# A change to a kernel

A Trainium2 kernel in raw Bass. Each change is traced through the code before it is run; then its result is given, and at the end why.

## The inputs

From the reference program:

~~~python
kernel_name = 'mk_prb_d1_jaxref_r8_18aa20'
~~~

The reference program's inputs, by name, type and shape:

~~~text
L0_attn_x: float32 [2, 1024, 256]
L0_attn_wq_down: float32 [256, 192]
L0_attn_wq_nope: float32 [192, 2048]
L0_attn_wq_rope: float32 [192, 1024]
L0_attn_wkv_down: float32 [256, 64]
L0_attn_wv_up: float32 [64, 3072]
L0_attn_wk_nope: float32 [64, 2048]
L0_attn_wk_rope: float32 [64, 1024]
L0_attn_wo: float32 [3072, 256]
L0_ffn_gate_w: float32 [32, 256]
L0_ffn_w_gate_proj: float32 [32, 96, 256]
L0_ffn_w_up_proj: float32 [32, 96, 256]
L0_ffn_w_down_proj: float32 [32, 256, 96]
~~~

## The kernel

This version passes the check below. Parts that the changes do not touch are left out, as marked.

~~~python
import numpy as np
import concourse.bass as bass
import concourse.mybir as mybir
from contextlib import ExitStack
F32 = mybir.dt.float32
F32R = mybir.dt.float32r
BF16 = mybir.dt.bfloat16
ALU = mybir.AluOpType
ACT = mybir.ActivationFunctionType
AXX = mybir.AxisListType.X
B, T, C = 2, 1024, 256
N = B * T
# ... lines 13 to 15 left out
E, I, TOPK = 32, 96, 8
P = 128
NT = N // P
CH = 512
NCH = N // CH
TPC = CH // P
# ... lines 22 to 24 left out
MASKED = -float(2 ** 120)
IT = E * I // P
PAIRSWAP = [x ^ 1 for x in range(32)]
def ge(engine, semaphore, value):
    if not isinstance(value, int) or value > 0:
# ... lines 30 to 35 stand in the diff
        ident = keep["ident"]
        x, xn, wl, wkg, stats, mv, var, std, rinv, tmp = tensors(nc, ctx, [
            ("x", [P, NT, C], F32), ("xn", [P, NT, C], F32),
            ("wl", [P, 2, 3 * P], F32), ("wkg", [P, 2, KVR + E], F32),
            ("stats", [P, NT, 6], F32), ("mv", [P, NT, 2], F32), ("var", [P, NT], F32), ("std", [P, NT], F32),
            ("rinv", [P, NT], F32), ("rtmp", [P, NT], F32)])
        xT, = tensors(nc, ctx, [("xT", [P, 2, N], F32)])
        ps_t = [[ctx.enter_context(nc.psum_tensor(f"ps_t{h}{k}", [P, CH], F32)) for k in range(2)] for h in range(2)]
        ps_l = [ctx.enter_context(nc.psum_tensor(f"ps_l{k}", [P, CH], F32)) for k in range(3)]
# ... lines 45 to 51 stand in the diff
        hi_copied, lo_done, ahead_loaded, xT_stored = sem("hi_copied"), sem("lo_done"), sem("ahead_loaded"), sem("xT_stored")
        block = ctx.enter_context(nc.Block())
        xv = d["x"].rearrange("(n p) c -> p n c", p=P)
        @block.sync
# ... lines 56 to 61 stand in the diff
            sp.dma_start(keep["raw_b"][:, :], d["b"][0]).then_inc(ahead_loaded, 16)
            for g in range(NCH):
                sp.wait_ge(xT_ready, 2 * (g + 1))
                sp.dma_start(d["xT"][:, :, g * CH:(g + 1) * CH], xT[:, :, g * CH:(g + 1) * CH]).then_inc(xT_stored, 16)
            sp.wait_ge(xT_stored, 16 * NCH)
            sp.wait_ge(ahead_loaded, 16 * 6)
        @block.vector
        def _(dve):
            def normalise(g):
                tiles = range(g * TPC, (g + 1) * TPC)
                q = slice(g * TPC, (g + 1) * TPC)
                dve.wait_ge(x_loaded[g], 16)
                for t in tiles:
                    nc.vector.bn_stats(stats[:, t, :], x[:, t, :]).then_inc(stats_done, 1)
                dve.wait_ge(stats_done, TPC * (g + 1))
                for t in tiles:
                    nc.vector.bn_aggr(mv[:, t, :], stats[:, t, :]).then_inc(aggregated, 1)
                dve.wait_ge(aggregated, TPC * (g + 1))
                nc.vector.tensor_scalar(var[:, q], mv[:, q, 1], EPS, None, ALU.add).then_inc(norm_step, 1)
                dve.wait_ge(std_done, g + 1)
                nc.vector.reciprocal(rinv[:, q], std[:, q]).then_inc(norm_step, 1)
                dve.wait_ge(norm_step, 6 * g + 2)
                nc.vector.tensor_tensor(tmp[:, q], rinv[:, q], rinv[:, q], ALU.mult).then_inc(norm_step, 1)
                dve.wait_ge(norm_step, 6 * g + 3)
                nc.vector.tensor_tensor(tmp[:, q], tmp[:, q], var[:, q], ALU.mult).then_inc(norm_step, 1)
                dve.wait_ge(norm_step, 6 * g + 4)
                nc.vector.tensor_scalar(tmp[:, q], tmp[:, q], -0.5, 1.5, ALU.mult, ALU.add).then_inc(norm_step, 1)
                dve.wait_ge(norm_step, 6 * g + 5)
                nc.vector.tensor_tensor(rinv[:, q], rinv[:, q], tmp[:, q], ALU.mult).then_inc(norm_step, 1)
                dve.wait_ge(norm_step, 6 * g + 6)
                for t in tiles:
                    nc.vector.tensor_scalar(xn[:, t, :], x[:, t, :], mv[:, t, 0:1], rinv[:, t:t + 1],
                                            ALU.subtract, ALU.mult).then_inc(normed, 1)
            def low_parts(g):
# ... lines 96 to 116 stand in the diff
            pool.wait_ge(y_zeroed, 1)
# ... lines 118 to 125 stand in the diff
            def take_xT(g):
                act.wait_ge(transposed, 2 * TPC * (g + 1))
                for k in range(2):
                    nc.scalar.activation(xT[:, k, g * CH:(g + 1) * CH], ps_t[g % 2][k][:, :], ACT.Copy).then_inc(xT_ready, 1)
            root(0)
# ... lines 131 to 133 left out
            for g in range(NCH):
                s = slice(g * CH, (g + 1) * CH)
                if g + 1 < NCH:
                    take_xT(g + 1)
                if g == 0:
# ... lines 139 to 150 stand in the diff
                nc.scalar.activation(keep["logits"][:, g * TPC:(g + 1) * TPC, :], nat[:, :, KVR:KVR + E], ACT.Copy).then_inc(hi_copied, 1)
        @block.tensor
        def _(pe):
            pe.wait_ge(ident_loaded, 16)
            def turn(g):
                ge(pe, xT_ready, 2 * (g - 1))
                for j in range(TPC):
                    t = g * TPC + j
                    pe.wait_ge(normed, t + 1)
                    for k in range(2):
                        nc.tensor.transpose(ps_t[g % 2][k][:, j * P:(j + 1) * P], xn[:, t, k * P:(k + 1) * P], ident[:, :]).then_inc(transposed, 1)
            turn(0)
# ... lines 163 to 184 stand in the diff
    for b in range(B):
        for name in STAGE:
            if (name in ("B", "WA") and b) or (first and b == 0 and name in ("Lp", "Yp0", "Yp1")):
                continue
            got.append((b, name))
    return got
FIRST, LATER = misc_order(True), misc_order(False)
AFTER_FIRST = len(PROLOGUE) + len(FIRST)
def misc(i, b, name):
    if b is None:
        n = PROLOGUE.index(name)
        return n, n % 2
    if isinstance(i, int) and i == 0:
        n = len(PROLOGUE) + FIRST.index((b, name))
        return n, n % 2
    pos = LATER.index((b, name))
    if isinstance(i, int):
        n = AFTER_FIRST + len(LATER) * (i - 1) + pos
        return n, n % 2
    return i * len(LATER) + (AFTER_FIRST - len(LATER) + pos), (AFTER_FIRST + pos) % 2
def misc_predecessor(i, b, name):
    if b is None:
        at = PROLOGUE.index(name) - 2
        return (0, None, PROLOGUE[at]) if at >= 0 else None
    if isinstance(i, int) and i == 0:
        at = FIRST.index((b, name)) - 2
# ... lines 211 to 217 stand in the diff
RING = 3
def ring_of(k):
    r = k - 1 if k < TPC else k - 2
    steps = [s for s in range(STEPS) if s not in (0, TPC)]
    if r >= RING:
# ... lines 223 to 235 left out
assert len(PIECE_AT) == NP
SIDE = {(0, 0): ["QR0"], (0, 1): ["KR0"], (1, 0): ["QR1"], (1, 1): ["KR1"], (2, 0): ["Lp"], (2, 1): ["QL0"], (3, 0): ["QL1"],
        (4, 1): ["L0"], (5, 1): ["Yp0"], (6, 1): ["Yp1"], (7, 0): ["B"], (7, 1): ["WA"], (10, 0): ["Y0"], (10, 1): ["Y1"]}
assert [x for at in sorted(SIDE) for x in SIDE[at]] == STAGE
U = 2 * STEPS
def attend(nc, d, keep):
    ctx = ExitStack()
    with ctx:
# ... lines 244 to 257 stand in the diff
            ("ohi", [P, CH], F32R), ("olo", [P, CH], F32R)])
        nm0, nm1, nm1c = tensors(nc, ctx, [("nm0", [P, 8], F32), ("nm1", [P, 2, 8], F32), ("nm1c", [P, 8], F32)])
        yacc = keep["yacc"]
        bank = lambda name: ctx.enter_context(nc.psum_tensor(name, [P, CH], F32))
        ps_s = [bank(f"ps_s{k}") for k in range(3)]
        ps_m = [bank(f"ps_m{k}") for k in range(2)]
        ps_o = bank("ps_o")
        ps_x = [bank(f"ps_x{k}") for k in range(2)]
        sem = lambda name: ctx.enter_context(nc.semaphore(name))
        a_loaded, b_loaded = sem("a_loaded"), sem("b_loaded")
        route_step, route_exp = sem("route_step"), sem("route_exp")
        scores_ready, exp_done, pv_done = sem("scores_ready"), sem("exp_done"), sem("pv_done")
# ... lines 270 to 282 stand in the diff
            with engine.Fori(1, PAIRS) as i:
                body(i)
        def probs(k, e):
            c, j, off, _ = step_of(k)
            if j == 0:
                return first[:, c, e, off:]
# ... lines 289 to 291 left out
        def consumed(i, b, name):
            s = 0 if b is None else i * 2 + b
            t = 0 if b is None else s + 1
            if name in ("QR0", "KR0", "QR1", "KR1"):
                return rope_in, t * 8 + 2 * (2 * int(name[2]) + (name[0] == "K")) + 2
            if name in ("QL0", "QL1"):
                return latent_lo, t * 4 + 2 * int(name[2]) + 2
            if name == "WA":
                return a_split, (0 if b is None else i + 1) * 4 + 4
            if name == "B":
                return b_split, i * 2 + 2
# ... lines 303 to 306 left out
        def _(sp):
            with sp.Fori(0, PAIRS) as i:
                sp.wait_ge(a_split, i * 4 + 4)
                sp.dma_start(raw_a[:, :], d["a"][i + 1]).then_inc(a_loaded, 16)
                sp.wait_ge(b_split, i * 2 + 2)
                sp.dma_start(raw_b[:, :], d["b"][i + 1]).then_inc(b_loaded, 16)
            sp.wait_ge(a_loaded, 16 * PAIRS)
            sp.wait_ge(b_loaded, 16 * PAIRS)
        @block.tensor
        def _(pe):
            def side(i, b, name, products):
                _, x = misc(i, b, name)
                last = misc_predecessor(i, b, name)
                if last is not None:
                    pe.wait_ge(*consumed(*last))
# ... lines 322 to 336 stand in the diff
                wo = raw_b[:, 256:1280].rearrange("p (e h n) -> p e h n", e=2, h=2)
                def products(out):
                    for e in range(2):
                        for h in range(2):
                            mm = nc.tensor.matmul(out[64 * e:64 * e + 64, 0:C], vt[:, e, h, :], wo[:, e, h, :], start=h == 0, stop=h == 1)
                    return mm
                side(i, b, "B", products)
            def project(i, b, name, p, to_b):
                c = int(name[2])
                s = slice((2 * to_b + c) * CH, (2 * to_b + c + 1) * CH)
                q1h, q1l, q2, kv = (keep[n][:, s] for n in ("q1hi", "q1lo", "q2", "kv"))
                hi, lo = (lhi, llo) if name[:2] == "QL" else (rhi, rlo)
                if name[:2] == "KR":
                    passes = [(rhi[:, 256:384], kv), (rlo[:, 256:384], kv)]
                else:
                    passes = [(hi[:, 0:P], q1h), (hi[:, 0:P], q1l), (hi[:, P:2 * P], q2), (lo[:, P:2 * P], q2), (lo[:, 0:P], q1h)]
                ge(pe, a_split, p * 4 + 4)
                def products(out):
                    for n, (w, x) in enumerate(passes):
                        mm = nc.tensor.matmul(out[:, :], w, x, start=n == 0, stop=n == len(passes) - 1)
                    return mm
                side(i, b, name, products)
            def piece(s, n, b):
                e, t, k0, keys = PIECES[n]
                ge(pe, piece_max, s * NP + n - 1)
# ... lines 362 to 367 left out
                mm = nc.tensor.matmul(out[:, 0:keys], qhi[b][e][:, t * P:(t + 1) * P], khi[b][e][:, k0:k0 + keys],
                                      start=True, stop=not diagonal)
                if diagonal:
                    mm = nc.tensor.matmul(out[:, keys - P:keys], mask16[:, :], ident16[:, :], start=False, stop=True)
                mm.then_inc(piece_ready, 1)
            def scores(s, b, k, e):
# ... lines 374 to 392 left out
                nc.tensor.matmul(out[:, off:], klo[b][e][:, kk], qhi[b][e][:, q], start=False, stop=True).then_inc(scores_ready, 1)
# ... lines 394 to 402 left out
            def row_sums(i, b, name, s, c):
                for e in range(2):
                    pe.wait_ge(*sums(s, c, 7 if c else 3, e))
                def products(out):
                    for e in range(2):
                        mm = nc.tensor.matmul(out[64 * e:64 * e + 64, :], ones[:, 0:64], first[:, c, e, :], start=True, stop=True)
                    return mm
                side(i, b, name, products)
            def project_out(i, b, name, s, c, m):
                pe.wait_ge(b_split, i * 2 + 2 if name[1] != "p" or b else i * 2)
                pe.wait_ge(olo_done, s * 2 + c + 1)
                def products(out):
                    cols = slice(m * P, (m + 1) * P)
                    nc.tensor.matmul(out[:, :], bhi[:, cols], ohi[:, :], start=True, stop=False)
                    nc.tensor.matmul(out[:, :], bhi[:, cols], olo[:, :], start=False, stop=False)
                    return nc.tensor.matmul(out[:, :], blo[:, cols], ohi[:, :], start=False, stop=True)
                side(i, b, name, products)
            def body(i):
                for b in range(B):
# ... lines 422 to 424 left out
                    for k in range(STEPS):
                        def side_work(half):
                            for name in SIDE.get((k, half), ()):
                                if name in ("B", "WA"):
                                    if b == 0:
                                        fold_b(i, b) if name == "B" else fold_a(i, b, i + 1)
# ... lines 431 to 450 left out
                        if k:
                            values(s, b, k - 1)
                        elif earlier:
                            values(s - 1, 1 - b, STEPS - 1)
# ... lines 455 to 464 stand in the diff
            s = 2 * PAIRS - 1
            values(s, 1, STEPS - 1)
            n = AFTER_FIRST + len(LATER) * (PAIRS - 1)
            for e in range(2):
# ... lines 469 to 479 stand in the diff
        @block.scalar
        def _(act):
            def exponent(s, k, e):
                c, j, off, _ = step_of(k)
                u = s * U + 2 * k + e
                act.wait_ge(scores_ready, u + 1)
                if j:
                    _, before = ring_of(k)
                    ge(act, pv_done, s * U + 2 * before + e + 1)
# ... lines 489 to 494 left out
                    ge(act, *sums(sb, cb, jb, e))
                nc.scalar.activation(probs(k, e), ps_s[(2 * k + e) % 3][:, off:], ACT.Exp, scale=SCALE).then_inc(exp_done, 1)
            def first_free(i, b, c):
                if c == 0:
                    if b == 1:
                        act.wait_ge(misc_ready, misc(i, 0, "L0")[0] + 1)
                    elif not isinstance(i, int):
                        act.wait_ge(misc_ready, misc(i, 0, "QR0")[0] - 2)
                elif b == 1 or not isinstance(i, int):
                    act.wait_ge(misc_ready, misc(i, b, "Lp")[0] + 1)
            def latent_hi(i, b, c, to_b):
                n, x = misc(i, b, f"QL{c}")
                act.wait_ge(misc_ready, n + 1)
                cs = slice(c * CH, (c + 1) * CH)
                nc.scalar.activation(qhi[to_b][1][0:64, cs], ps_x[x][0:64, :], ACT.Copy).then_inc(hi_done, 1)
                nc.scalar.activation(qhi[to_b][0][64:P, cs], ps_x[x][64:P, :], ACT.Copy).then_inc(hi_done, 1)
            def rope_hi(s, c, to_b):
                cs = slice(c * CH, (c + 1) * CH)
                for g, to in ((2 * c, qhi), (2 * c + 1, khi)):
                    act.wait_ge(rope_sum, s * 4 + g + 1)
                    nc.scalar.activation(to[to_b][0][0:64, cs], t1[0:64, g, :], ACT.Copy).then_inc(hi_done, 1)
                    nc.scalar.activation(to[to_b][1][64:P, cs], t1[64:P, g, :], ACT.Copy).then_inc(hi_done, 1)
            def shift_matrix(s, c):
# ... lines 518 to 523 left out
                for e in range(2):
                    for t in range(TPC):
                        m = (nm1c if c else nm0)[:, e * TPC + t:e * TPC + t + 1]
                        nc.scalar.activation(shift[:, c, e, t * P:(t + 1) * P], ident[:, :], ACT.Copy, scale=m).then_inc(
                            shift1_done if c else shift0_done, 1)
            def copy_out(s, c):
                act.wait_ge(pv_done, s * U + (U if c else 8))
                ge(act, on_done, s * 2 + c)
                nc.scalar.activation(oe[:, :], ps_o[:, :], ACT.Copy).then_inc(o_copied, 1)
            def out_hi(s, c, last_y):
# ... lines 534 to 536 left out
                nc.scalar.activation(ohi[:, :], on[:, :], ACT.Copy).then_inc(ohi_done, 1)
            def body(i):
                for b in range(B):
                    s = i * 2 + b
                    earlier = b == 1 or not isinstance(i, int)
                    for k in range(STEPS):
# ... lines 543 to 552 left out
                        if k == 3:
                            latent_hi(i, b, 1, 1 - b)
                            rope_hi(s + 1, 0, 1 - b)
                            if earlier:
                                last = misc(i, 0, "Y1")[0] if b else misc(i, 0, "QR0")[0] - 1
# ... lines 558 to 561 left out
                            rope_hi(s + 1, 1, 1 - b)
                        if k == 7:
                            out_hi(s, 0, misc(i, b, "Yp1")[0] if earlier else None)
                        if k == 8:
                            shift_matrix(s + 1, 0)
# ... lines 567 to 574 stand in the diff
                rope_hi(0, c, 0)
            shift_matrix(0, 0)
            pairs_loop(act, body)
            s = 2 * PAIRS - 1
            copy_out(s, 1)
            out_hi(s, 1, AFTER_FIRST + len(LATER) * (PAIRS - 1) - 1)
        @block.vector
        def _(dve):
            def rope_products(i, b, name, g, s):
                n, x = misc(i, b, name)
                c = g // 2
                ge(dve, rope_lo, (s - 1) * 8 + 2 * g + 2)
                dve.wait_ge(misc_ready, n + 1)
                nc.vector.tensor_tensor(t1[:, g, :], ps_x[x][:, :], cosv[:, c * CH:(c + 1) * CH], ALU.mult).then_inc(rope_in, 1)
                nc.vector.stream_shuffle(sh[:, g, :], ps_x[x][:, :], PAIRSWAP).then_inc(rope_in, 1)
            def latent_low(i, b, c, s, to_b):
                _, x = misc(i, b, f"QL{c}")
                cs = slice(c * CH, (c + 1) * CH)
                dve.wait_ge(hi_done, s * 12 + 2 * c + 2)
                nc.vector.tensor_tensor(qlo[to_b][1][0:64, cs], ps_x[x][0:64, :], qhi[to_b][1][0:64, cs].bitcast(F32),
                                        ALU.subtract).then_inc(latent_lo, 1)
                nc.vector.tensor_tensor(qlo[to_b][0][64:P, cs], ps_x[x][64:P, :], qhi[to_b][0][64:P, cs].bitcast(F32),
                                        ALU.subtract).then_inc(latent_lo, 1)
            def split_a(i, b, p):
                n, x = misc(i, b, "WA")
                ge(dve, a_loaded, p * 16)
                nc.vector.tensor_copy(rhi[:, :], raw_a[:, 640:1024]).then_inc(a_split, 1)
                dve.wait_ge(misc_ready, n + 1)
                nc.vector.tensor_copy(lhi[:, :], ps_x[x][:, 0:256]).then_inc(a_split, 1)
                dve.wait_ge(a_split, p * 4 + 2)
                nc.vector.tensor_tensor(rlo[:, :], raw_a[:, 640:1024], rhi[:, :].bitcast(F32), ALU.subtract).then_inc(a_split, 1)
                nc.vector.tensor_tensor(llo[:, :], ps_x[x][:, 0:256], lhi[:, :].bitcast(F32), ALU.subtract).then_inc(a_split, 1)
            def split_b(i, b):
                n, x = misc(i, b, "B")
                dve.wait_ge(misc_ready, n + 1)
                nc.vector.tensor_copy(bhi[:, :], ps_x[x][:, 0:256]).then_inc(b_split, 1)
                dve.wait_ge(b_split, i * 2 + 1)
                nc.vector.tensor_tensor(blo[:, :], ps_x[x][:, 0:256], bhi[:, :].bitcast(F32), ALU.subtract).then_inc(b_split, 1)
# ... lines 613 to 616 left out
            def maximum(s, n):
# ... lines 618 to 624 left out
                to = nm0[:, col:col + 1] if t < TPC else nm1[:, int(k0 > 0), col:col + 1]
                nc.vector.tensor_reduce(out=to, in_=ps_m[n % 2][:, 0:keys], axis=AXX, op=ALU.max, negate=True).then_inc(piece_max, 1)
            def add_probs(s, k):
# ... lines 628 to 633 left out
                nc.vector.tensor_tensor(first[:, c, 0, off:], first[:, c, 0, off:], probs(k, 0), ALU.add).then_inc(sum_dve, 1)
            def normalise(n, x, s, c):
                dve.wait_ge(misc_ready, n + 1)
                ge(dve, on_done, s * 2 + c)
                nc.vector.reciprocal(rec[:, :], ps_x[x][:, :]).then_inc(rec_done, 1)
                dve.wait_ge(rec_done, s * 2 + c + 1)
                dve.wait_ge(o_copied, s * 2 + c + 1)
                ge(dve, olo_done, s * 2 + c)
                nc.vector.tensor_tensor(on[:, :], oe[:, :], rec[:, :], ALU.mult).then_inc(on_done, 1)
            def add_out(n, x, s, b, c, m):
                dve.wait_ge(misc_ready, n + 1)
                ge(dve, y_added, s * 4 + 2 * c + m - 4)
                at = slice(b * T + c * CH, b * T + (c + 1) * CH)
                nc.vector.tensor_tensor(yacc[:, m, at], yacc[:, m, at], ps_x[x][:, :], ALU.add).then_inc(y_added, 1)
# ... lines 648 to 650 left out
            def body(i):
                for b in range(B):
                    s = i * 2 + b
                    earlier = b == 1 or not isinstance(i, int)
                    for k in range(STEPS):
# ... lines 656 to 669 left out
                        for slot in range(4):
# ... lines 671 to 677 left out
                            if k == 10 and slot in (0, 2):
                                add_out(*misc(i, b, f"Y{slot // 2}"), s, b, 0, slot // 2)
                        if k % TPC or k > TPC:
                            add_probs(s, k)
                        if k == 4:
                            normalise(*misc(i, b, "L0"), s, 0)
            def route_choice():
                for t in range(NT):
                    nc.vector.max(top[:, t, :], logits[:, t, :]).then_inc(route_step, 1)
                dve.wait_ge(route_step, NT)
                nc.vector.tensor_tensor(shifted[:, :, :], logits[:, :, :], top[:, :, 0:1].broadcast_to([P, NT, E]),
                                        ALU.subtract).then_inc(route_step, 1)
                for t in range(NT):
                    nc.vector.match_replace(rest[:, t, :], top[:, t, :], logits[:, t, :], MASKED * 64).then_inc(route_step, 1)
            def route_weights():
                dve.wait_ge(route_step, 2 * NT + 1)
                nc.vector.tensor_tensor(rest[:, :, :], rest[:, :, :], logits[:, :, :], ALU.not_equal).then_inc(route_step, 1)
                dve.wait_ge(route_step, 2 * NT + 2)
                dve.wait_ge(route_exp, 1)
                nc.vector.tensor_tensor(rest[:, :, :], rest[:, :, :], shifted[:, :, :], ALU.mult).then_inc(route_step, 1)
                dve.wait_ge(route_step, 2 * NT + 3)
                nc.vector.tensor_reduce(out=total[:, :], in_=rest[:, :, :], axis=AXX, op=ALU.add).then_inc(route_step, 1)
                dve.wait_ge(route_step, 2 * NT + 4)
                nc.vector.reciprocal(total[:, :], total[:, :]).then_inc(route_step, 1)
                dve.wait_ge(route_step, 2 * NT + 5)
                for half in range(2):
# ... lines 704 to 710 stand in the diff
                latent_low(0, None, c, 0, 0)
            for n in range(NP):
                maximum(0, n)
# ... lines 714 to 722 stand in the diff
                c = g // 2
                pool.wait_ge(rope_in, s * 8 + 2 * g + 2)
                nc.gpsimd.tensor_tensor(sh[:, g, :], sh[:, g, :], sinv[:, c * CH:(c + 1) * CH], ALU.mult).then_inc(rope_sin, 1)
                pool.wait_ge(rope_sin, s * 4 + g + 1)
                nc.gpsimd.tensor_tensor(t1[:, g, :], t1[:, g, :], sh[:, g, :], ALU.add).then_inc(rope_sum, 1)
            def rope_low(s, g, to_b, before):
                c = g // 2
                cs = slice(c * CH, (c + 1) * CH)
                hi, lo = (khi, klo) if g % 2 else (qhi, qlo)
# ... lines 732 to 734 left out
                for e, rows in ((0, slice(0, 64)), (1, slice(64, P))):
                    ge(pool, rope_lo, s * 8 + 2 * g + e)
                    nc.gpsimd.tensor_tensor(lo[to_b][e][rows, cs], t1[rows, g, :], hi[to_b][e][rows, cs].bitcast(F32),
                                            ALU.subtract).then_inc(rope_lo, 1)
                pool.wait_ge(rope_lo, s * 8 + 2 * g + 2)
            def add_probs(s, k):
# ... lines 741 to 746 left out
                nc.gpsimd.tensor_tensor(first[:, c, 1, off:], first[:, c, 1, off:], probs(k, 1), ALU.add).then_inc(sum_pool, 1)
            def out_low(s, c):
                pool.wait_ge(ohi_done, s * 2 + c + 1)
                nc.gpsimd.tensor_tensor(olo[:, :], on[:, :], ohi[:, :].bitcast(F32), ALU.subtract).then_inc(olo_done, 1)
# ... lines 751 to 778 left out
ROUND = 1024
UNITS = ROUND // CH
SLOTS = 3
UP_AT, DOWN_AT, SEL_AT, TW = C, 2 * C, 3 * C, 3 * C + P
def mix(nc, d, keep, out):
    ctx = ExitStack()
    with ctx:
        yacc, w2, ident = keep["yacc"], keep["w2"], keep["ident"]
# ... lines 787 to 789 left out
        raw, whi, wlo, gs, hf, hh, hl = tensors(nc, ctx, [
            ("raw", [P, SLOTS, TW], F32), ("whi", [P, SLOTS, TW], F32R), ("wlo", [P, SLOTS, SEL_AT], F32R),
            ("gs", [P, 2, CH], F32), ("hf", [P, 2, CH], F32), ("hh", [P, 2, CH], F32R), ("hl", [P, 2, CH], F32R)])
        bank = lambda name: ctx.enter_context(nc.psum_tensor(name, [P, CH], F32))
        ps_y = [[bank(f"ps_y{m}{c}") for c in range(UNITS)] for m in range(2)]
        ps_g, ps_u, ps_w, ps_t = bank("ps_g"), bank("ps_u"), bank("ps_w"), bank("ps_tr")
        sem = lambda name: ctx.enter_context(nc.semaphore(name))
        x_loaded, res_loaded, w_loaded = sem("xT_loaded"), sem("res_loaded"), [sem(f"w_loaded{q}") for q in range(SLOTS)]
        w_transposed, w_hi, w_lo = sem("w_transposed"), sem("w_hi"), sem("w_lo")
        zeroed, x_hi, x_lo, expert_hi, expert_lo = sem("zeroed"), sem("x_hi"), sem("x_lo"), sem("expert_hi"), sem("expert_lo")
        weights_bcast, gate_ready, up_ready, silu_done, gated, h_done, h_hi, h_lo, down_done = (
            sem("weights_bcast"), sem("gate_ready"), sem("up_ready"), sem("silu_done"), sem("gated"), sem("h_done"),
            sem("h_hi"), sem("h_lo"), sem("down_done"))
        y_summed, y_transposed, y_final, stored = sem("y_summed"), sem("y_transposed"), sem("y_final"), sem("stored")
# ... lines 804 to 806 left out
        ROUNDS = N // ROUND
        TR = ROUND // P
# ... lines 809 to 815 left out
        def _(sp):
# ... lines 817 to 833 left out
            at = (ROUNDS - 1) * TR
# ... lines 835 to 842 left out
        def _(pe):
            for g in range(NCH):
                for j in range(TPC):
                    mm = nc.tensor.transpose(turned(g)[0:2 * E, j * P:(j + 1) * P], w2[:, g * TPC + j, :], ident[:, :])
# ... lines 847 to 849 left out
            def down(r, i, q, c, first):
# ... lines 851 to 853 left out
                for m in range(2):
                    cols = slice(DOWN_AT + m * P, DOWN_AT + (m + 1) * P)
                    nc.tensor.matmul(ps_y[m][c][:, :], whi[:, q, cols], hh[:, c, :], start=first, stop=False, skip_group_check=True)
                    nc.tensor.matmul(ps_y[m][c][:, :], whi[:, q, cols], hl[:, c, :], start=False, stop=False, skip_group_check=True)
                    mm = nc.tensor.matmul(ps_y[m][c][:, :], wlo[:, q, cols], hh[:, c, :], start=False, stop=True, skip_group_check=True)
                mm.then_inc(down_done, 1)
            def turn_back(r):
                for t in range(TR):
# ... lines 862 to 864 left out
                    for m in range(2):
                        mm = nc.tensor.transpose(ps_t[:, (t % 2) * C + m * P:(t % 2) * C + (m + 1) * P],
                                                 yacc[:, m, r * ROUND + t * P:r * ROUND + (t + 1) * P], ident[:, :])
                    mm.then_inc(y_transposed, 1)
            for r in range(ROUNDS):
                pe.wait_ge(x_lo, 2 * r + 2)
                def body(i):
                    for q in range(SLOTS):
                        for c in range(UNITS):
# ... lines 874 to 879 left out
                            for out_ps, w0, done in ((ps_g, 0, gate_ready), (ps_u, UP_AT, up_ready)):
                                if done is up_ready:
                                    ge(pe, h_done, n)
                                for k in range(2):
                                    cols = slice(w0 + k * P, w0 + (k + 1) * P)
                                    nc.tensor.matmul(out_ps[:, :], whi[:, q, cols], xhi[:, k, tokens], start=k == 0, stop=False)
                                    nc.tensor.matmul(out_ps[:, :], whi[:, q, cols], xlo[:, k, tokens], start=False, stop=False)
                                    mm = nc.tensor.matmul(out_ps[:, :], wlo[:, q, cols], xhi[:, k, tokens], start=False, stop=k == 1)
# ... lines 888 to 900 left out
        def _(act):
# ... lines 902 to 914 left out
            for r in range(ROUNDS):
                def body(i):
                    for q in range(SLOTS):
                        for c in range(UNITS):
# ... lines 919 to 925 left out
                            nc.scalar.activation(hh[:, c, :], hf[:, c, :], ACT.Copy).then_inc(h_hi, 1)
# ... lines 927 to 930 left out
        def _(dve):
            def split_x(r):
                for k in range(2):
                    dve.wait_ge(x_hi, 2 * r + k + 1)
                    at = slice(r * ROUND, (r + 1) * ROUND)
                    nc.vector.tensor_tensor(xlo[:, k, at], xtf[:, k, :], xhi[:, k, at].bitcast(F32), ALU.subtract).then_inc(x_lo, 1)
            def split_weights(q, n):
                dve.wait_ge(expert_hi, n + 1)
                nc.vector.tensor_tensor(wlo[:, q, :], raw[:, q, 0:SEL_AT], whi[:, q, 0:SEL_AT].bitcast(F32), ALU.subtract).then_inc(expert_lo, 1)
            def add_residual(r):
                dve.wait_ge(res_loaded, 16)
                for t in range(0, TR, 2):
                    dve.wait_ge(y_transposed, r * TR + t + 2)
                    for h in range(2):
                        n = r * TR + t + h
                        nc.vector.tensor_tensor(yout[:, n, :], xres[:, n, :], ps_t[:, h * C:(h + 1) * C], ALU.add).then_inc(y_final, 1)
            nc.vector.memset(wst[2 * E:P, :].bitcast(F32), 0.0).then_inc(zeroed, 1)
            for g in range(NCH):
                at = slice(g * CH, (g + 1) * CH)
                dve.wait_ge(w_hi, g + 1)
                nc.vector.tensor_tensor(wst[E:2 * E, at], turned(g)[E:2 * E, :], wst[E:2 * E, at].bitcast(F32), ALU.subtract).then_inc(w_lo, 1)
            split_weights(0, 0)
            split_x(0)
            for r in range(ROUNDS):
# ... lines 955 to 972 left out
                for c in range(UNITS):
                    dve.wait_ge(down_done, (r + 1) * UR - (UNITS - 1 - c))
                    for m in range(2):
                        at = slice(r * ROUND + c * CH, r * ROUND + (c + 1) * CH)
                        nc.vector.tensor_tensor(yacc[:, m, at], yacc[:, m, at], ps_y[m][c][:, :], ALU.add).then_inc(y_summed, 1)
            add_residual(ROUNDS - 1)
        @block.gpsimd
        def _(pool):
            for r in range(ROUNDS):
                def body(i):
                    for q in range(SLOTS):
                        for c in range(UNITS):
                            n = i * (SLOTS * UNITS) + (r * UR + q * UNITS + c)
                            pool.wait_ge(h_hi, n + 1)
                            ge(pool, down_done, n - 1)
                            nc.gpsimd.tensor_tensor(hl[:, c, :], hf[:, c, :], hh[:, c, :].bitcast(F32), ALU.subtract).then_inc(h_lo, 1)
                tiles_loop(pool, body)
def build(nc, d, out):
    ctx = ExitStack()
    with ctx:
        keep = {}
        for name, shape, dt in (("ident", [P, P], F32), ("w2", [P, NT, 2 * E], F32), ("yacc", [P, 2, N], F32)):
            keep[name] = ctx.enter_context(nc.sbuf_tensor(name, shape, dt))
# ... lines 996 to 1005 stand in the diff
def laid_out(inputs):
    g = {k: np.asarray(v) for k, v in inputs.items()}
    wqd, wkvd = g["L0_attn_wq_down"], g["L0_attn_wkv_down"]
    wl = np.concatenate([wqd, wqd[:, P:], wkvd, wkvd], axis=1)
    wkg = np.concatenate([wkvd, g["L0_ffn_gate_w"].T], axis=1)
# ... lines 1011 to 1016 left out
    for p in range(PAIRS):
        for e in range(2):
# ... lines 1019 to 1023 left out
            for half in range(2):
                r = slice(h * D + 96 * half, h * D + 96 * half + 96)
                b[p, :, 128 * e + 64 * half:128 * e + 64 * half + 64] = wvu[:, r].T
                b[p, :, 256 + 512 * e + 256 * half:512 + 512 * e + 256 * half] = wo[r, :]
        r = slice(p * P, (p + 1) * P)
# ... lines 1029 to 1061 left out
~~~

## The check

Each version is built for the chip and then run in the instruction-level simulator with its race detector on. The run must end, and the outputs must be finite and agree with the reference within bounds. A version can fail by a data race, a semaphore race, a deadlock, NaN or inf, wrong values, a read of memory that it has not written, or a refusal by the build. The simulator fills memory that was never written with NaN and refuses most reads of bytes that still belong to an earlier tile.

## Change 1, to the kernel above

~~~diff
--- before.py
+++ after.py
@@ -30,6 +30,14 @@
         engine.wait_ge(semaphore, value)
 def tensors(nc, ctx, specs):
     return [ctx.enter_context(nc.sbuf_tensor(name, shape, dt)) for name, shape, dt in specs]
+def fold_nope(nc, raw_a, out):
+    qn = raw_a[:, 0:512].rearrange("p (e n) -> p e n", e=2)
+    kn = raw_a[:, 512:640].rearrange("p (e n) -> p e n", e=2)
+    for part in range(2):
+        for at, e in ((0, 1), (64, 0)):
+            mm = nc.tensor.matmul(out[:, part * P + at:part * P + at + 64], qn[:, e, part * P:(part + 1) * P],
+                                  kn[:, e, :], start=True, stop=True)
+    return mm
 def prepare(nc, d, keep):
     ctx = ExitStack()
     with ctx:
@@ -45,7 +53,7 @@
         ps_n = ctx.enter_context(nc.psum_tensor("ps_n", [P, CH], F32))
         sem = lambda name: ctx.enter_context(nc.semaphore(name))
         x_loaded = [sem(f"x_loaded{g}") for g in range(NCH)]
-        y_zeroed, ident_loaded = sem("y_zeroed"), sem("ident_loaded")
+        y_zeroed, ident_loaded, consts16_done, folded = sem("y_zeroed"), sem("ident_loaded"), sem("consts16_done"), sem("folded")
         weights_loaded, stats_done, aggregated, norm_step = sem("weights_loaded"), sem("stats_done"), sem("aggregated"), sem("norm_step")
         std_done, normed, transposed, xT_ready = sem("std_done"), sem("normed"), sem("transposed"), sem("xT_ready")
         latent_ready, natural_ready = sem("latent_ready"), sem("natural_ready")
@@ -56,6 +64,10 @@
         def _(sp):
             for g in range(NCH):
                 sp.dma_start(x[:, g * TPC:(g + 1) * TPC, :], xv[:, g * TPC:(g + 1) * TPC, :]).then_inc(x_loaded[g], 16)
+                if g == 0:
+                    sp.dma_start(wl[:, :, :], d["wl"]).then_inc(weights_loaded, 16)
+                if g == 1:
+                    sp.dma_start(wkg[:, :, :], d["wkg"]).then_inc(weights_loaded, 16)
             for name, to in (("cos", keep["cosv"]), ("sin", keep["sinv"]), ("ones", keep["ones"]), ("mask", keep["raw_mask"])):
                 sp.dma_start(to[:, :], d[name]).then_inc(ahead_loaded, 16)
             sp.dma_start(keep["raw_a"][:, :], d["a"][0]).then_inc(ahead_loaded, 16)
@@ -96,21 +108,29 @@
                 s = slice(g * CH, (g + 1) * CH)
                 b, c = g // 2, g % 2
                 cs = slice(c * CH, (c + 1) * CH)
-                dve.wait_ge(hi_copied, 7 * g + 3)
-                for lo, ps, hi in (
-                        (keep["q1lo"][:, s], ps_l[0][:, :], keep["q1hi"][:, s]),
-                        (keep["q2"][64:P, s], ps_l[1][64:P, :], keep["q2"][64:P, s])):
+                for count, lo, ps, hi in (
+                        (1, keep["kv"][64:P, s], ps_l[2][64:P, :], keep["kv"][64:P, s]),
+                        (2, keep["klo"][b][0][64:P, cs], ps_l[2][64:P, :], keep["khi"][b][0][64:P, cs]),
+                        (3, keep["klo"][b][1][0:64, cs], ps_l[2][0:64, :], keep["khi"][b][1][0:64, cs]),
+                        (4, keep["q1lo"][:, s], ps_l[0][:, :], keep["q1hi"][:, s]),
+                        (5, keep["q2"][64:P, s], ps_l[1][64:P, :], keep["q2"][64:P, s])):
+                    dve.wait_ge(hi_copied, 7 * g + count)
                     nc.vector.tensor_tensor(lo, ps, hi.bitcast(F32), ALU.subtract).then_inc(lo_done, 1)
-                dve.wait_ge(hi_copied, 7 * g + 5)
-                for lo, ps, hi in (
-                        (keep["klo"][b][0][64:P, cs], ps_l[2][64:P, :], keep["khi"][b][0][64:P, cs]),
-                        (keep["klo"][b][1][0:64, cs], ps_l[2][0:64, :], keep["khi"][b][1][0:64, cs]),
-                        (keep["kv"][64:P, s], ps_l[2][64:P, :], keep["kv"][64:P, s])):
-                    nc.vector.tensor_tensor(lo, ps, hi.bitcast(F32), ALU.subtract).then_inc(lo_done, 1)
+            def split_first_weights():
+                dve.wait_ge(ahead_loaded, 16 * 6)
+                raw = keep["raw_a"][:, 640:1024]
+                nc.vector.tensor_copy(keep["rhi"][:, :], raw).then_inc(keep["a_split"], 1)
+                dve.wait_ge(folded, 1)
+                nc.vector.tensor_copy(keep["lhi"][:, :], ps_t[0][0][:, 0:256]).then_inc(keep["a_split"], 1)
+                dve.wait_ge(keep["a_split"], 2)
+                nc.vector.tensor_tensor(keep["rlo"][:, :], raw, keep["rhi"][:, :].bitcast(F32), ALU.subtract).then_inc(keep["a_split"], 1)
+                nc.vector.tensor_tensor(keep["llo"][:, :], ps_t[0][0][:, 0:256], keep["lhi"][:, :].bitcast(F32), ALU.subtract).then_inc(keep["a_split"], 1)
             for g in range(NCH):
                 normalise(g)
             for g in range(NCH):
                 low_parts(g)
+                if g == 2:
+                    split_first_weights()
         @block.gpsimd
         def _(pool):
             nc.gpsimd.memset(keep["yacc"][:, :, :], 0.0).then_inc(y_zeroed, 1)
@@ -118,8 +138,6 @@
         @block.scalar
         def _(act):
             act.dma_start(ident[:, :], d["ident"]).then_inc(ident_loaded, 16)
-            act.dma_start(wl[:, :, :], d["wl"]).then_inc(weights_loaded, 16)
-            act.dma_start(wkg[:, :, :], d["wkg"]).then_inc(weights_loaded, 16)
             def root(g):
                 act.wait_ge(norm_step, 6 * g + 1)
                 nc.scalar.activation(std[:, g * TPC:(g + 1) * TPC], var[:, g * TPC:(g + 1) * TPC], ACT.Sqrt).then_inc(std_done, 1)
@@ -139,12 +157,19 @@
                     root(3)
                 b, c = g // 2, g % 2
                 cs = slice(c * CH, (c + 1) * CH)
-                act.wait_ge(latent_ready, 3 * (g + 1))
-                nc.scalar.activation(keep["q1hi"][:, s], ps_l[0][:, :], ACT.Copy).then_inc(hi_copied, 1)
-                nc.scalar.activation(keep["q2"][:, s], ps_l[1][:, :], ACT.Copy).then_inc(hi_copied, 1)
+                act.wait_ge(latent_ready, 3 * g + 1)
                 nc.scalar.activation(keep["kv"][:, s], ps_l[2][:, :], ACT.Copy).then_inc(hi_copied, 1)
                 nc.scalar.activation(keep["khi"][b][0][64:P, cs], ps_l[2][64:P, :], ACT.Copy).then_inc(hi_copied, 1)
                 nc.scalar.activation(keep["khi"][b][1][0:64, cs], ps_l[2][0:64, :], ACT.Copy).then_inc(hi_copied, 1)
+                act.wait_ge(latent_ready, 3 * g + 2)
+                nc.scalar.activation(keep["q1hi"][:, s], ps_l[0][:, :], ACT.Copy).then_inc(hi_copied, 1)
+                act.wait_ge(latent_ready, 3 * g + 3)
+                nc.scalar.activation(keep["q2"][:, s], ps_l[1][:, :], ACT.Copy).then_inc(hi_copied, 1)
+                if g == 1:
+                    act.wait_ge(ident_loaded, 16)
+                    act.wait_ge(ahead_loaded, 16 * 6)
+                    for to, of in (("ident16", "ident"), ("ones16", "ones"), ("mask16", "raw_mask")):
+                        nc.scalar.activation(keep[to][:, :], keep[of][:, :], ACT.Copy).then_inc(consts16_done, 1)
                 act.wait_ge(natural_ready, g + 1)
                 nat = ps_n[:, 0:TPC * (KVR + E)].rearrange("p (t n) -> p t n", t=TPC)
                 nc.scalar.activation(keep["kvn"][:, g * TPC:(g + 1) * TPC, :], nat[:, :, 0:KVR], ACT.Copy).then_inc(hi_copied, 1)
@@ -163,22 +188,28 @@
             pe.wait_ge(weights_loaded, 32)
             for g in range(NCH):
                 s = slice(g * CH, (g + 1) * CH)
-                if g + 1 < NCH:
+                if g + 1 < NCH - 1:
                     turn(g + 1)
                 pe.wait_ge(xT_ready, 2 * (g + 1))
-                ge(pe, lo_done, 5 * g)
-                ge(pe, hi_copied, 7 * g)
-                for m in range(3):
+                for m, lows in ((2, 3), (0, 4), (1, 5)):
+                    ge(pe, lo_done, 5 * (g - 1) + lows if g else 0)
+                    ge(pe, hi_copied, 7 * (g - 1) + lows if g else 0)
                     for k in range(2):
                         mm = nc.tensor.matmul(ps_l[m][:, :], wl[:, k, m * P:(m + 1) * P], xT[:, k, s], start=k == 0, stop=k == 1)
                     mm.then_inc(latent_ready, 1)
+                ge(pe, hi_copied, 7 * g)
                 for j in range(TPC):
                     for k in range(2):
                         mm = nc.tensor.matmul(ps_n[:, j * (KVR + E):(j + 1) * (KVR + E)], xT[:, k, (g * TPC + j) * P:(g * TPC + j + 1) * P],
                                               wkg[:, k, :], start=k == 0, stop=k == 1)
                 mm.then_inc(natural_ready, 1)
+                if g == 1:
+                    turn(3)
+                    pe.wait_ge(xT_ready, 6)
+                    pe.wait_ge(ahead_loaded, 16 * 6)
+                    fold_nope(nc, keep["raw_a"], ps_t[0][0]).then_inc(folded, 1)
 STEPS = 12
-PROLOGUE = ["WA", "QR0", "KR0", "QR1", "KR1", "QL0", "QL1"]
+PROLOGUE = ["QR0", "KR0", "QR1", "KR1", "QL0", "QL1"]
 STAGE = ["QR0", "KR0", "QR1", "KR1", "Lp", "QL0", "QL1", "L0", "Yp0", "Yp1", "B", "WA", "Y0", "Y1"]
 def misc_order(first):
     got = []
@@ -211,7 +242,7 @@
         return (0, *FIRST[at]) if at >= 0 else (0, None, PROLOGUE[at])
     at = LATER.index((b, name)) - 2
     return (i, *LATER[at]) if at >= 0 else (i - 1, *LATER[at])
-assert len(LATER) % 2 == 0 and (AFTER_FIRST - len(LATER)) % 2 == 0
+assert len(LATER) % 2 == 0
 def step_of(k):
     c, j = (0, k) if k < TPC else (1, k - TPC)
     return c, j, max(0, j * P - c * CH), j * P >= c * CH
@@ -244,14 +275,12 @@
         khi, klo, kvn = keep["khi"], keep["klo"], keep["kvn"]
         qhi, qlo = ([[ctx.enter_context(nc.sbuf_tensor(f"q{w}{b}{e}", [P, T], F32R)) for e in range(2)] for b in range(B)]
                     for w in ("hi", "lo"))
-        cosv, sinv, ident, ones, raw_mask, raw_a, raw_b = (keep[n] for n in ("cosv", "sinv", "ident", "ones", "raw_mask", "raw_a", "raw_b"))
-        ident16, ones16, mask16, rest, shifted, top, total = tensors(nc, ctx, [
-            ("ident16", [P, P], BF16), ("ones16", [P, P], BF16), ("mask16", [P, P], BF16),
+        cosv, sinv, ident, ones, raw_a, raw_b = (keep[n] for n in ("cosv", "sinv", "ident", "ones", "raw_a", "raw_b"))
+        ident16, ones16, mask16, rhi, rlo, lhi, llo = (keep[n] for n in ("ident16", "ones16", "mask16", "rhi", "rlo", "lhi", "llo"))
+        rest, shifted, top, total = tensors(nc, ctx, [
             ("rest", [P, NT, E], F32), ("shifted", [P, NT, E], F32), ("top", [P, NT, 8], F32), ("total", [P, NT], F32)])
         logits, w2 = keep["logits"], keep["w2"]
-        rhi, rlo, lhi, llo, bhi, blo = tensors(nc, ctx, [
-            ("rhi", [P, 384], F32R), ("rlo", [P, 384], F32R), ("lhi", [P, 256], F32R), ("llo", [P, 256], F32R),
-            ("bhi", [P, 256], F32R), ("blo", [P, 256], F32R)])
+        bhi, blo = tensors(nc, ctx, [("bhi", [P, 256], F32R), ("blo", [P, 256], F32R)])
         t1, sh, first, ring, shift, oe, rec, on, ohi, olo = tensors(nc, ctx, [
             ("t1", [P, 4, CH], F32), ("sh", [P, 4, CH], F32), ("first", [P, 2, 2, CH], F32), ("ring", [P, RING, 2, CH], F32),
             ("shift", [P, 2, 2, CH], BF16), ("oe", [P, CH], F32), ("rec", [P, CH], F32), ("on", [P, CH], F32),
@@ -270,13 +299,12 @@
         misc_ready = sem("misc_ready")
         piece_ready, piece_max, halves_joined = sem("piece_ready"), sem("piece_max"), sem("halves_joined")
         shift0_done, shift1_done = sem("shift0_done"), sem("shift1_done")
-        a_split, b_split = sem("a_split"), sem("b_split")
+        a_split, b_split = keep["a_split"], sem("b_split")
         rope_in, rope_sin, rope_sum = sem("rope_in"), sem("rope_sin"), sem("rope_sum")
         hi_done, latent_lo, rope_lo = sem("hi_done"), sem("latent_lo"), sem("rope_lo")
         sum_pool, sum_dve = sem("sum_pool"), sem("sum_dve")
         o_copied, rec_done, on_done, ohi_done, olo_done, y_added = (sem("o_copied"), sem("rec_done"), sem("on_done"),
                                                                     sem("ohi_done"), sem("olo_done"), sem("y_added"))
-        consts16_done = sem("consts16_done")
         block = ctx.enter_context(nc.Block())
         def pairs_loop(engine, body):
             body(0)
@@ -322,15 +350,7 @@
                 products(ps_x[x]).then_inc(misc_ready, 1)
             def fold_a(i, b, p):
                 ge(pe, a_loaded, p * 16)
-                qn = raw_a[:, 0:512].rearrange("p (e n) -> p e n", e=2)
-                kn = raw_a[:, 512:640].rearrange("p (e n) -> p e n", e=2)
-                def products(out):
-                    for part in range(2):
-                        for at, e in ((0, 1), (64, 0)):
-                            mm = nc.tensor.matmul(out[:, part * P + at:part * P + at + 64], qn[:, e, part * P:(part + 1) * P],
-                                                  kn[:, e, :], start=True, stop=True)
-                    return mm
-                side(i, b, "WA", products)
+                side(i, b, "WA", lambda out: fold_nope(nc, raw_a, out))
             def fold_b(i, b):
                 ge(pe, b_loaded, i * 16)
                 vt = raw_b[:, 0:256].rearrange("p (e h n) -> p e h n", e=2, h=2)
@@ -455,10 +475,8 @@
                         maxima(2)
                         side_work(1)
                         maxima(3)
-            fold_a(0, None, 0)
-            for name in PROLOGUE[1:]:
+            for name in PROLOGUE:
                 project(0, None, name, 0, 0)
-            pe.wait_ge(consts16_done, 3)
             for n in range(NP):
                 piece(0, n, 0)
             pairs_loop(pe, body)
@@ -469,11 +487,11 @@
                 pe.wait_ge(*sums(s, 1, 7, e))
             pe.wait_ge(y_added, s * 4 + 2)
             for e in range(2):
-                mm = nc.tensor.matmul(ps_x[0][64 * e:64 * e + 64, :], ones[:, 0:64], first[:, 1, e, :], start=True, stop=True)
+                mm = nc.tensor.matmul(ps_x[n % 2][64 * e:64 * e + 64, :], ones[:, 0:64], first[:, 1, e, :], start=True, stop=True)
             mm.then_inc(misc_ready, 1)
             pe.wait_ge(olo_done, 2 * s + 2)
             for m in range(2):
-                out, cols = ps_x[1 - m], slice(m * P, (m + 1) * P)
+                out, cols = ps_x[(n + 1 + m) % 2], slice(m * P, (m + 1) * P)
                 nc.tensor.matmul(out[:, :], bhi[:, cols], ohi[:, :], start=True, stop=False)
                 nc.tensor.matmul(out[:, :], bhi[:, cols], olo[:, :], start=False, stop=False)
                 nc.tensor.matmul(out[:, :], blo[:, cols], ohi[:, :], start=False, stop=True).then_inc(misc_ready, 1)
@@ -567,8 +585,6 @@
                         if k == 6 and b == 0 and not earlier:
                             act.wait_ge(route_step, NT + 1)
                             nc.scalar.activation(shifted[:, :, :], shifted[:, :, :], ACT.Exp).then_inc(route_exp, 1)
-            for to, of in ((ident16, ident[:, :]), (ones16, ones[:, :]), (mask16, raw_mask[:, :])):
-                nc.scalar.activation(to[:, :], of, ACT.Copy).then_inc(consts16_done, 1)
             for c in range(2):
                 latent_hi(0, None, c, 0)
             for c in range(2):
@@ -704,7 +720,6 @@
                     nc.vector.tensor_tensor(w2[:, :, half * E:(half + 1) * E], rest[:, :, :],
                                             total[:, :].rearrange("p (n o) -> p n o", o=1).broadcast_to([P, NT, E]),
                                             ALU.mult).then_inc(route_step, 1)
-            split_a(0, None, 0)
             for c in range(2):
                 rope(0, None, c, 0)
             for c in range(2):
@@ -714,9 +729,9 @@
             pairs_loop(dve, body)
             s = 2 * PAIRS - 1
             n = AFTER_FIRST + len(LATER) * (PAIRS - 1)
-            normalise(n, 0, s, 1)
+            normalise(n, n % 2, s, 1)
             for m in range(2):
-                add_out(n + 1 + m, 1 - m, s, 1, 1, m)
+                add_out(n + 1 + m, (n + 1 + m) % 2, s, 1, 1, m)
         @block.gpsimd
         def _(pool):
             def rope_sum_of(s, g):
@@ -996,10 +1011,13 @@
         with ExitStack() as inner:
             for name, shape, dt in (("q1hi", [P, N], F32R), ("q1lo", [P, N], F32R), ("q2", [P, N], F32R), ("kv", [P, N], F32R),
                                     ("kvn", [P, NT, KVR], F32), ("logits", [P, NT, E], F32), ("cosv", [P, T], F32), ("sinv", [P, T], F32),
-                                    ("ones", [P, P], F32), ("raw_mask", [P, P], F32), ("raw_a", [P, 1024], F32), ("raw_b", [96, 1280], F32)):
+                                    ("ones", [P, P], F32), ("raw_mask", [P, P], F32), ("raw_a", [P, 1024], F32), ("raw_b", [96, 1280], F32),
+                                    ("ident16", [P, P], BF16), ("ones16", [P, P], BF16), ("mask16", [P, P], BF16),
+                                    ("rhi", [P, 384], F32R), ("rlo", [P, 384], F32R), ("lhi", [P, 256], F32R), ("llo", [P, 256], F32R)):
                 keep[name] = inner.enter_context(nc.sbuf_tensor(name, shape, dt))
             for w in ("khi", "klo"):
                 keep[w] = [[inner.enter_context(nc.sbuf_tensor(f"{w}{b}{e}", [P, T], F32R)) for e in range(2)] for b in range(B)]
+            keep["a_split"] = inner.enter_context(nc.semaphore("a_split"))
             prepare(nc, d, keep)
             attend(nc, d, keep)
         mix(nc, d, keep, out)
~~~

### Trace

1. Hunks in order.
- `fold_nope` lifts the four WA matmuls out of `fold_a`.
- `prepare` gains semaphores `consts16_done` and `folded`.
- The SP queue takes the `wl` and `wkg` loads from the Activation queue.
- `low_parts` is reordered, with one `hi_copied` wait per item; `split_first_weights` is added on Vector.
- Scalar copies `ps_l[2]` first, then `ps_l[0]`, then `ps_l[1]`, and casts the 16-bit constants at g == 1.
- PE runs m in the order 2, 0, 1 with per-bank waits, moves `turn(3)` and folds into `ps_t[0][0]`.
- PROLOGUE loses "WA" and half of an assert goes.
- `attend` takes `ident16`, `rhi`, `a_split` and others from `keep`; its prologue fold, split and casts go.
- The tail banks become `n % 2`, and `keep` grows.

2. Loads. Does `weights_loaded` still reach 32? SP issues `wl` at g == 0 and `wkg` at g == 1, 16 each, and PE waits for 32, the full count of both. The six `ahead_loaded` transfers are issued before SP's first `xT_ready` wait, so 96 is reachable without PE.

3. PE latent loop. For g = 0 the thresholds are 0. For g = 1 they are 3, 4, 5 on both `lo_done` and `hi_copied`; for g = 3 they are 13, 14, 15 and 17, 18, 19. The first three copies and first three lows of a group use `ps_l[2]`, the fourth `ps_l[0]`, the fifth `ps_l[1]`. Each matmul therefore follows both readers of its own bank. `latent_ready` 3g+1, 3g+2, 3g+3 matches banks 2, 0, 1. `ps_n` is covered by `ge(pe, hi_copied, 7 * g)`.

4. Scalar copies against Vector lows, g = 0. Scalar issues kv from `ps_l[2][:, :]` (count 1), then khi from `ps_l[2][64:P, :]` (count 2), then khi from `ps_l[2][0:64, :]` (count 3). Vector's first item is `(1, keep["kv"][64:P, s], ps_l[2][64:P, :], ...)` after `dve.wait_ge(hi_copied, 7 * g + count)`, that is 1. The SBUF data is ordered: kv has been written, and the khi copies read PSUM rather than kv. Is the bank ordered? At `hi_copied` = 1 Scalar still owes its second read of `ps_l[2][64:P, :]`, and nothing makes either engine wait for the other. Both cover partitions 64 to 127, quadrants 2 and 3, of one bank.

5. The Trainium skill's PSUM page says that two engines on one bank and quadrant together raise `PSUM_COLLISION`, a Scalar read beside a Vector read included, and that readers then mostly get wrong data. The removed code waited for `7 * g + 5` before any Vector read of `ps_l[2]`; its earlier reads used `ps_l[0]` and `ps_l[1]` while Scalar was on `ps_l[2]`. That separation is gone. With count 2, Vector reads [64:P] while Scalar's third copy reads [0:64], which is different quadrants; item 1 is the overlap. For g = 1 the thresholds are 8 and 9, with the same shape. Vector can be late for g = 0 because of the normalise work, but in later groups it waits on `hi_copied`, so the overlap is real.

6. `turn` and the fold. Are all groups turned once? `turn(0)` comes before the loop, `turn(1)` at g = 0, `turn(2)` at g = 1, `turn(3)` after the natural matmuls of g = 1; g = 2 and 3 add none. `turn(3)` uses `ps_t[1]` after `xT_ready` 4. The fold waits for `xT_ready` 6, which is both copies of `take_xT(2)` out of `ps_t[0]`, issued by Scalar at the start of its g = 1. No later transpose touches `ps_t[0][0]`, and `take_xT(3)` reads `ps_t[1]`.

7. Deadlock around `folded`? Vector reaches `split_first_weights` after `low_parts(2)`, which needs the g = 2 latents, issued after the fold. PE g = 3 first needs `lo_done` 13, already supplied by `low_parts(2)`. Scalar's g = 1 constants need only DMAs. `turn(3)` needs `normed` 16, which depends on `root(3)` in Scalar's g == 0. No cycle appears.

8. Weight split. `rhi` and `lhi` are written, `wait_ge(a_split, 2)` follows, then `rlo` and `llo` take the count to 4. `raw_a` and the fold are guarded by `ahead_loaded` 96 and `folded` 1. In `attend`, `ge(pe, a_split, p * 4 + 4)` is met at p = 0, and SP may overwrite `raw_a` only after 4, when its prologue readers are finished. Pair 1 raises the count to 8 as before.

9. Misc numbering. FIRST has 28 - 2 - 3 = 23 entries, LATER 26, and PROLOGUE falls from 7 to 6, so AFTER_FIRST goes from 30 to 29. Is the dropped half of the assert needed? A dynamic i gives n = 26i + 3 + pos and bank (29 + pos) % 2, the same parity. FIRST's initial "QR0" is n = 6 with predecessor `PROLOGUE[-2]` = "QL0", n = 4, the same bank. An even LATER length keeps parity across pairs.

10. Tail. n is odd, so the row sums go to `ps_x[1]`, and the m = 0, 1 outputs to banks 0 and 1. Vector uses `n % 2` and `(n + 1 + m) % 2`, which agree. `y_added` s*4+2 frees both banks; `olo_done` 2s+2 follows the reciprocal that read bank 1 before m = 1 writes it.

11. Constants and space. `ident16`, `ones16` and `mask16` are written on Scalar after `ident_loaded` and `ahead_loaded`, in an earlier block than their PE readers, so the removed `consts16_done` wait has that boundary instead. How the block ends lies outside the printed lines. The moved tensors total 768 + 3072 + 2048 = 5888 bytes; `attend` keeps its sum, and `prepare` stands near 170 KiB of 208.

12. Weighing. Counts, banks, numbering and lifetimes close. What remains is step 4: Vector and Scalar reading `ps_l[2]` partitions 64 to 127 with no order between them, where the old 7g+5 wait kept them apart. Values would agree if only byte overlap with a write were examined, which leaves some room for a pass. As a forecast, the PSUM bank conflict is reported first.

Verdict before the run: it fails with a data race (chance of passing: 39 in 100).

### Result

The version failed with a data race.

~~~text
PsumBankConflict: PSUM bank conflict (core 0): DVE READ(ps_l2) and the earlier Activation READ(ps_l2) both use PSUM bank 6, partitions 64-95, and nothing orders them: the earlier instruction is Activation instruction #11 and engine DVE is only synchronized with Activation instructions through #10.
Prior Instruction I-254 : ACT Activation out=[dt.float32r@khi00_set+65536:[[1024, 64], [1, 512]]] in=[dt.float32@ps_l2_set+32768:[[512, 64], [1, 512]], 0, 1, 0] func=ActivationFunctionType.Copy  update:S[hi_copied]++1
Current Instruction I-185 : DVE TensorTensor wait:S[hi_copied]>=1 out=[dt.float32r@kv_set+131072:[[2048, 64], [1, 512]]] in=[dt.float32@ps_l2_set+32768:[[512, 64], [1, 512]], dt.float32@kv_set+131072:[[2048, 64], [1, 512]]] op=AluOpType.subtract  update:S[lo_done]++1
~~~

## Trying a fix

Step 4 found it: I-185 is the count-1 item of `low_parts`, I-254 the `khi00` copy, Activation #11, whose increment makes `hi_copied` 2. The item must wait for 2; the third copy reads only partitions 0 to 63. No other printed item has this slip.

~~~diff
--- before.py
+++ after.py
@@ -110,5 +110,5 @@
                 cs = slice(c * CH, (c + 1) * CH)
                 for count, lo, ps, hi in (
-                        (1, keep["kv"][64:P, s], ps_l[2][64:P, :], keep["kv"][64:P, s]),
+                        (2, keep["kv"][64:P, s], ps_l[2][64:P, :], keep["kv"][64:P, s]),
                         (2, keep["klo"][b][0][64:P, cs], ps_l[2][64:P, :], keep["khi"][b][0][64:P, cs]),
                         (3, keep["klo"][b][1][0:64, cs], ps_l[2][0:64, :], keep["khi"][b][1][0:64, cs]),
~~~

At 7g + 2 both Scalar reads of partitions 64 to 127 are done, and the third copy uses the other two quadrants. Scalar makes that copy without waiting for Vector, so no cycle is added; order and totals of `lo_done` stay, so PE's thresholds hold. No space changes. A hidden second fault is the main risk, chiefly in left-out lines that may rest on the old PROLOGUE length or on the removed constants wait. Chance of passing: 85 in 100.

The patched version passed the check.

The run confirms that count 2 orders the kv subtract behind both Scalar reads of its quadrants, and that the simulator accepts disjoint quadrants of one bank; the patched version was not run on a chip. It cures the fault with no more order than needed, and gives up only the kv subtract's overlap with the `khi` copy. The forecast's remark on left-out lines was a guess; the run showed no such fault.

## Why change 1 failed

The deciding rule is in the Trainium skill's PSUM page: two engines must not use one bank and quadrant at once, read against read included. Before the change, `dve.wait_ge(hi_copied, 7 * g + 5)` kept Vector's reads of `ps_l[2]` behind all of Scalar's. On a chip the failing version would end in `PSUM_COLLISION`, or read wrong data, whenever the two reads overlap.

The trace in hindsight. The forecast was right: step 4 decided it, and step 5 gave the rule and the lost wait.

One slip, in step 7: "PE g = 3 first needs `lo_done` 13". PE first meets `pe.wait_ge(xT_ready, 2 * (g + 1))`, which is 8; 13 is the next wait. Scalar's `take_xT(3)` supplies 8 after `turn(3)`, so no cycle follows.

Step 11's "near 170 KiB" uses the constant `KVR`, whose line is left out, and its block boundary rests on lines not printed.

The passing run of the patched version settles for the simulator the doubts about the fold, misc numbering, tail banks and constants, which it keeps unchanged. The failing run's message settles the closing doubt on read against read: the checker does report it.

To carry over. When a wait on a PSUM evacuation is split into per-item counts, check that every access by another engine to that bank and quadrant, read or write, is ordered before or after the item, and not only that the SBUF operand has been written; two reads by different engines conflict too.
